# A change to a kernel

A Trainium2 kernel in raw Bass. Each change is traced through the code before it is run; then its result is given, and at the end why.

## The inputs

From the reference program:

~~~python
kernel_name = 'mk_adaln_ffn_d1_seqx_r8_d5fad7'
~~~

The reference program's inputs, by name, type and shape:

~~~text
x: float32 [16, 128, 128]
cond_64: float32 [16, 64]
mask_BxS_bf1: bool [16, 128]
L0_cond_g_norm: float32 [128]
L0_cond_Wq: float32 [128, 1024]
L0_cond_Wkv: float32 [128, 128]
L0_cond_q_scale: float32 [64]
L0_cond_k_scale: float32 [64]
L0_cond_null_attn_bias: float32 [16]
L0_cond_w0: float32 [1, 128]
L0_cond_b0: float32 [128]
L0_cond_g0: float32 [128]
L0_cond_w1: float32 [128, 128]
L0_cond_b1: float32 [128]
L0_cond_g1: float32 [128]
L0_cond_w2: float32 [128, 16]
L0_cond_b2: float32 [16]
L0_cond_Wout: float32 [1024, 128]
L0_cond_g_out: float32 [128]
L0_ffn_sg: float32 [352, 128]
L0_ffn_su: float32 [352, 128]
L0_ffn_sd: float32 [128, 352]
L0_ffn_rg: float32 [7, 352, 128]
L0_ffn_ru: float32 [7, 352, 128]
L0_ffn_rd: float32 [7, 128, 352]
L0_ffn_wr: float32 [7, 128]
L0_ffn_rb: float32 [7]
~~~

## The kernel

This version passes the check below. Parts that the changes do not touch are left out, as marked.

~~~python
from contextlib import ExitStack
import concourse.bass as bass
from concourse import mybir
ALU = mybir.AluOpType
ACT = mybir.ActivationFunctionType
AX_X = mybir.AxisListType.X
F32 = mybir.dt.float32
F32R = mybir.dt.float32r
I32 = mybir.dt.int32
U32 = mybir.dt.uint32
P = 128
NEG = -1e30
EPS = 1e-5
NORM_GUARD_SQ = 1e-24
RSQRT_MAGIC = float(0x5F3759DF)
def need(eng, sem, value):
    if not isinstance(value, int) or value > 0:
        eng.wait_ge(sem, value)
def adaln_ffn_kernel(nc: bass.Bass, x, cond, mask, g_norm, wq, wkv, q_scale, k_scale, null_bias, w0, b0, g0,
                     w1, b1, g1, w2, b2, wout, g_out, shared_gate, shared_up, shared_down, routed_gate, routed_up, routed_down, router_w, router_bias, out):
    NB, S, D = x.shape
    H = null_bias.shape[0]
    DH = cond.shape[1]
    HD = H * DH
    NE, I, _ = routed_gate.shape
    assert S == P and D == P and 2 * DH == P
    SCALE = 8.0
    KEYS = S + 1
    VW = DH + 1
    HC = 4
    NCH = H // HC
    QT = HD // P
    HALF = QT // 2
    STAGES = 4
    Y_FIRST = NB - STAGES
    PEEL = 4
    CHAIN = 11
    SMALL_DMAS, MLP_DMAS, EXPERT_DMAS = 4, 12, 5
    NULL_ROWS = 5 * H
    ICH = 3
    IC = -(-I // ICH)
    E = NE + 1
    EARLY = 4
    TOP = 2
    ROUTED = (TOP * NB * S + NE * (P - 1)) // P
    TILES = NB + ROUTED
    SHARE_AT, DEST_AT, ROW = D, D + 1, D + 2
    NOWHERE = 1 << 20
    RING = 4
    LAPS = (TILES - NB - RING) // RING
    ctx = ExitStack()
    with ctx:
        def sb(name, shape, dt=F32):
            return ctx.enter_context(nc.sbuf_tensor(name, shape, dt))
        def sem(name):
            return ctx.enter_context(nc.semaphore(name))
        def shared(tile, at, *shape, parts=P):
            n = 1
            for k in shape:
                n *= k
            dims = " ".join(f"d{k}" for k in range(len(shape)))
            return tile[0:parts, at:at + n].rearrange(f"p ({dims}) -> p {dims}", **{f"d{k}": v for k, v in enumerate(shape)})
        bank = [ctx.enter_context(nc.psum_tensor(f"bank{i}", [P, 512], F32)) for i in range(8)]
        bias_dram = nc.dram_tensor("bias_rows", (H, P, 2 * P), F32, kind="Internal").ap()
        sent_dram = nc.dram_tensor("sent_rows", (ROUTED * P, ROW), F32, kind="Internal").ap()
        result_dram = nc.dram_tensor("result_rows", (TOP * NB * S, D), F32, kind="Internal").ap()
# ... lines 67 to 73 left out
        gcol = sb("gcol", [P, 1])
        kq = sb("kq", [P, 3, DH])
        stat = sb("stat", [P, 8, 32])
        kraw = sb("kraw", [P, NB + 1, DH])
        KB = sb("KB", [P, NB, 2, KEYS])
        V1 = sb("V1", [P, NB, VW])
        NV = sb("NV", [NULL_ROWS, H, VW], F32R)
        bias = sb("bias", [P, H, KEYS])
        biasm_space = sb("biasm_space", [P, 2 * H * KEYS])
        BIASM_FREE = 2 * ICH * IC + 2 * ICH * P
        biasm = shared(biasm_space, 0, 2, H, KEYS)
        kdup = shared(biasm_space, 0, NB + 1, 2, DH)
        madd = sb("madd", [P, NB, KEYS])
        b2r = sb("b2r", [P, H])
        nullb = sb("nullb", [P, H])
        w2_sb = sb("w2_sb", [P, H])
        pos = sb("pos", [P, 1])
        bst = sb("bst", [P, 6])
        bmv = sb("bmv", [P, 2])
        brs = sb("brs", [P, 4])
        hrev = sb("hrev", [P, H])
        hrevT = sb("hrevT", [H, 2 * P])
        q_space = sb("q_space", [P, 2 * QT * P])
        qT = shared(q_space, 0, 2, QT * P)
        mlp_w = shared(q_space, 0, 1, P)
        mlp_r = shared(q_space, P, 5, P)
        hA = shared(q_space, 6 * P, P)
        hB = shared(q_space, 7 * P, P)
        sq = sb("sq", [P, QT * P])
        mask_u8 = sq[:, 0:NB * S // 4].bitcast(mask.dtype).rearrange("p (b s) -> p b s", b=NB)
        hsel = sb("hsel", [P, QT, H])
        rn = sb("rn", [P, 2, H])
        norm_in = sb("norm_in", [P, 2, 32])
        p_space = sb("p_space", [P, 2 * H * KEYS])
        Pb = shared(p_space, 0, 2, H, KEYS)
        squares = shared(p_space, 0, NB, D)
        ksq = shared(p_space, H * KEYS, NB + 1, DH)
        null_v = shared(biasm_space, (NB + 1) * 2 * DH, H, VW, parts=NULL_ROWS)
        mx = sb("mx", [P, 2, H])
        pT = sb("pT", [P, 2, HC * P])
        pnT = sb("pnT", [NULL_ROWS, P], F32R)
        pn3 = sb("pn3", [P, NULL_ROWS // H, H], F32R)
        inv_den = sb("inv_den", [P, HC])
        o_space = sb("o_space", [P, 2 * HD])
        o_sb = shared(o_space, 0, 2, HD)
        draw = shared(o_space, 0, 2, ICH * IC)
        oT_space = sb("oT_space", [P, 2 * QT * P])
        oT = shared(oT_space, 0, 2, QT * P)
        graw = shared(oT_space, 0, 2, 2, ICH, D, parts=IC)
        y_sb = xn
        y_squares = xnT[:, :].rearrange("p (b d) -> p b d", b=NB)
        send = (shared(p_space, 0, NB, ROW), shared(biasm_space, BIASM_FREE, NB, ROW))
        GH = sb("GH", [P, E, 2, I], F32R)
        GL = sb("GL", [P, E, 2, I], F32R)
        DT = sb("DT", [IC, E, ICH, D])
        YT = xnT
        yh = sb("yh", [P, 2, P], F32R)
        yl = sb("yl", [P, 2, P], F32R)
        act_sb = shared(sq, 0, 2, I)
        h_sb = shared(biasm_space, 0, 2, ICH * IC)
        hT = shared(biasm_space, 2 * ICH * IC, 2, ICH * P, parts=IC)
# ... lines 135 to 142 left out
        PAD = NB // 2
        EPAD = 4
        L = shared(o_space, 0, NB, NE)
# ... lines 146 to 159 left out
        before = shared(q_space, 2 * P, P)
        ones = shared(q_space, 3 * P, P)
        tile_float = shared(q_space, 4 * P + RING * ROW + 2 * ROUTED, ROUTED)
        TABLE = -(-ROUTED // RING) * RING + 2 * RING
# ... lines 164 to 170 left out
        gor = sb("gor", [P, D])
        dma_x, dma_wq, dma_small, dma_mask, dma_mlp, dma_wo, dma_wr = (sem(n) for n in (
            "dma_x", "dma_wq", "dma_small", "dma_mask", "dma_mlp", "dma_wo", "dma_wr"))
        dma_expert = [sem(f"dma_expert{i}") for i in range(2)]
        bias_stored, bias_loaded, out_stored = sem("bias_stored"), sem("bias_loaded"), sem("out_stored")
        const_made, pool_step, dve_step, act_step, pe_step = (sem(n) for n in (
            "const_made", "pool_step", "dve_step", "act_step", "pe_step"))
        mask_made, null_made, null_split, pn_high, pn_split = (sem(n) for n in (
            "mask_made", "null_made", "null_split", "pn_high", "pn_split"))
        expert_turned, expert_high, expert_low, expert_down = (sem(n) for n in (
            "expert_turned", "expert_high", "expert_low", "expert_down"))
        q_made, q_kept, q_squared, sumsq_made, rnorm_step, rnorm_made = (sem(n) for n in (
            "q_made", "q_kept", "q_squared", "sumsq_made", "rnorm_step", "rnorm_made"))
        biasm_made, scored, biased, maxed, shifted, exped = (sem(n) for n in (
            "biasm_made", "scored", "biased", "maxed", "shifted", "exped"))
        p_turned, p_kept, pn_turned, pn_kept, mixed, den_made, o_kept = (sem(n) for n in (
            "p_turned", "p_kept", "pn_turned", "pn_kept", "mixed", "den_made", "o_kept"))
        o_turned, oT_kept, y_made, y_kept = (sem(n) for n in ("o_turned", "oT_kept", "y_made", "y_kept"))
        yh_made, yl_made, gate_made, up_made, silu_made, h_made, h_turned, hT_kept, down_made, down_kept, fin_made = (
            sem(n) for n in ("yh_made", "yl_made", "gate_made", "up_made", "silu_made", "h_made", "h_turned",
                             "hT_kept", "down_made", "down_kept", "fin_made"))
        (rows_filled, rows_sent, sort_consts, load_made, ranks_made, table_made, row_index_made, send0_made, send1_made,
         tile_turned, dest_kept) = (sem(n) for n in (
             "rows_filled rows_sent sort_consts load_made ranks_made table_made row_index_made send0_made send1_made "
             "tile_turned dest_kept").split())
        rows_loaded = [sem(f"rows_loaded{m}") for m in range(RING)]
        result_sent = [sem(f"result_sent{m}") for m in range(RING)]
        result_loaded = [sem(f"result_loaded{g}") for g in range(NB // 4)]
        (mlp_normed, mlp_active, mlp_turned, mlp_kept, mlp_made, hrev_made, w_scaled, x_centred, x_squared, x_normed,
         x_turned, xT_kept, kv_made, k_kept, k_squared, k_normed, k_turned, kT_kept, kT_odd_kept, y_centred, y_squared, y_normed,
         y_turned, yT_kept, router_turned, router_kept, logits_made, gap_made, gap_exped) = (sem(n) for n in (
             "mlp_normed mlp_active mlp_turned mlp_kept mlp_made hrev_made w_scaled x_centred x_squared x_normed "
             "x_turned xT_kept kv_made k_kept k_squared k_normed k_turned kT_kept kT_odd_kept y_centred y_squared y_normed "
             "y_turned yT_kept router_turned router_kept logits_made gap_made gap_exped").split())
        block = ctx.enter_context(nc.Block())
        def spread(ap, n):
            return ap.unsqueeze(2).to_broadcast([ap.shape[0], ap.shape[1], n])
        def row(v, n=P):
            return bass.AP(v.tensor, v.offset, [[0, n], [1, v.shape[-1]]])
        def run_steps(eng, step):
            for t in range(PEEL):
                step(t, t % 2, lambda k, t=t: 0 <= t - k < NB)
            with eng.Fori(0, (NB - PEEL) // 2) as i:
                for p in range(2):
                    step(2 * i + (PEEL + p), p, lambda k: True)
            for t in range(NB, NB + STAGES):
                step(t, t % 2, lambda k, t=t: 0 <= t - k < NB)
        def turned_bank(t, c):
            return (5, 0, 1, 2)[c] if isinstance(t, int) and t == NB + 1 else 5
        def run_tiles(eng, step):
            def single(u):
                step(u, u % RING, u // RING, lambda k: None if not 0 <= u - k < TILES else
                     "shared" if u - k < NB else "routed")
            for u in range(RING):
# ... lines 225 to 235 left out
        def load_expert(sp, e, p):
            full = (ICH - 1) * IC
            if isinstance(e, int) and e == 0:
                ups, down = (shared_gate, shared_up), shared_down
            else:
                ups = tuple(w[bass.ds(e - 1, 1), :, :].rearrange("a i d -> (a i) d") for w in (routed_gate, routed_up))
                down = routed_down[bass.ds(e - 1, 1), :, :].rearrange("a h i -> (a h) i")
            for k, src in enumerate(ups):
                sp.dma_start(graw[:, p, k, 0:ICH - 1, :],
                             src[0:full, :].rearrange("(c p) d -> p c d", p=IC)).then_inc(dma_expert[p], 16)
                sp.dma_start(graw[0:I - full, p, k, ICH - 1, :], src[full:I, :]).then_inc(dma_expert[p], 16)
            sp.dma_start(draw[:, p, 0:I], down).then_inc(dma_expert[p], 16)
        @block.sync
        def _(sp):
# ... lines 250 to 254 left out
            sp.dma_start(kq[:, 1, :], row(k_scale)).then_inc(dma_small, 16)
            sp.dma_start(kraw[:, NB, :], row(cond[0, :])).then_inc(dma_small, 16)
            sp.dma_start(null_v[:, :, 0:DH], bass.AP(cond.tensor, cond[1, :].offset,
                                                     [[0, NULL_ROWS], [0, H], [1, DH]])).then_inc(dma_small, 16)
            for e in range(E):
                need(sp, expert_turned, 3 * (e - 1))
                load_expert(sp, e, e % 2)
            sp.wait_ge(const_made, 19)
            sp.dma_start(sent_dram.rearrange("(t p) c -> p t c", p=P),
                         fill_row[:, :].unsqueeze(1).to_broadcast([P, ROUTED, ROW])).then_inc(rows_filled, 16)
            def load_rows(r, m):
                sp.dma_start(rows_in[:, m, :], sent_dram[bass.ds(r * P, P), :]).then_inc(rows_loaded[m], 16)
# ... lines 267 to 286 left out
                             xs[:, 4 * g:4 * g + 4, :]).then_inc(out_stored, 16)
            sp.wait_ge(out_stored, 16 * (NB // 4))
        @block.gpsimd
        def _(pool):
            done = 0
            def own(ins):
                nonlocal done
                done += 1
                ins.then_inc(pool_step, 1)
                pool.wait_ge(pool_step, done)
            own(nc.gpsimd.memset(ident[:, :], 0.0))
            nc.gpsimd.affine_select(out=ident[:, :], in_=ident[:, :], compare_op=ALU.not_equal, fill=1.0, base=0,
                                    pattern=[[-1, P]], channel_multiplier=1).then_inc(const_made, 1)
            own(nc.gpsimd.memset(hsel[:, :, :], 1.0))
            own(nc.gpsimd.affine_select(out=hsel[:, :, :], in_=hsel[:, :, :], compare_op=ALU.is_ge, fill=0.0, base=0,
                                        pattern=[[2 * DH, QT], [-DH, H]], channel_multiplier=1))
            nc.gpsimd.affine_select(out=hsel[:, :, :], in_=hsel[:, :, :], compare_op=ALU.is_ge, fill=0.0, base=DH - 1,
                                    pattern=[[-2 * DH, QT], [DH, H]], channel_multiplier=-1).then_inc(const_made, 1)
            nc.gpsimd.iota(pos[:, :], pattern=[[0, 1]], base=P - 1, channel_multiplier=-1,
                           allow_small_or_imprecise_dtypes=True).then_inc(const_made, 1)
            nc.gpsimd.iota(iota7[:, :], pattern=[[1, NE]], base=0, channel_multiplier=0,
                           allow_small_or_imprecise_dtypes=True).then_inc(const_made, 1)
            nc.gpsimd.memset(V1[:, :, DH:VW], 1.0).then_inc(const_made, 1)
            nc.gpsimd.memset(draw[:, :, I:ICH * IC], 0.0).then_inc(const_made, 1)
            nc.gpsimd.memset(KB[:, :, :, :], 0.0).then_inc(const_made, 1)
            nc.gpsimd.memset(hrevT[:, P:2 * P], NEG).then_inc(const_made, 1)
            nc.gpsimd.memset(fill_row[:, 0:DEST_AT], 0.0).then_inc(const_made, 1)
            nc.gpsimd.memset(madd[:, :, S:KEYS], 0.0).then_inc(const_made, 1)
            nc.gpsimd.memset(null_v[:, :, DH:VW], 1.0).then_inc(const_made, 1)
            nc.gpsimd.memset(NV[:, :, :].bitcast(F32), 0.0).then_inc(const_made, 1)
            nc.gpsimd.memset(pn3[:, :, :].bitcast(F32), 0.0).then_inc(const_made, 1)
            nc.gpsimd.memset(fill_row[:, DEST_AT:ROW].bitcast(I32), NOWHERE).then_inc(const_made, 1)
            nc.gpsimd.iota(iota_tile[:, :], pattern=[[1, ROUTED]], base=0, channel_multiplier=0,
                           allow_small_or_imprecise_dtypes=True).then_inc(const_made, 1)
            nc.gpsimd.iota(dest[:, :, :], pattern=[[NB * S, TOP], [S, NB]], base=0, channel_multiplier=1).then_inc(const_made, 1)
            nc.gpsimd.memset(row_index[:, :, :], 0).then_inc(const_made, 1)
            nc.gpsimd.memset(dest_ring[:, :], 0).then_inc(const_made, 1)
            nc.gpsimd.memset(tile_expert[:, :], 1).then_inc(const_made, 1)
            pool.wait_ge(dma_wq, 48)
            nc.gpsimd.tensor_scalar(wkv_sb[:, :], wkv_sb[:, :], gcol[:, 0:1], None, ALU.mult).then_inc(w_scaled, 1)
            nc.gpsimd.tensor_scalar(wq_sb[:, :], wq_sb[:, :], gcol[:, 0:1], None, ALU.mult).then_inc(w_scaled, 1)
            pool.wait_ge(w_scaled, 2)
            pool.wait_ge(dma_small, 16 * SMALL_DMAS)
            pool.wait_ge(const_made, 19)
            for at in (0, 2 * H, 4 * H):
                rows = slice(at, at + H)
                nc.gpsimd.affine_select(out=null_v[rows, :, :], in_=null_v[rows, :, :], compare_op=ALU.is_equal, fill=0.0,
                                        base=0, pattern=[[-1, H], [0, VW]], channel_multiplier=1).then_inc(null_made, 1)
            pool.wait_ge(hrev_made, 1)
            pool.dma_start(bias_dram, hrevT[:, :].unsqueeze(1).to_broadcast([H, P, 2 * P])).then_inc(bias_stored, 16)
# ... lines 337 to 342 left out
            pool.wait_ge(dma_mlp, 16 * MLP_DMAS)
            def step(t, p, on):
                for c in range(NCH):
                    heads = slice(c * HC, (c + 1) * HC)
                    if on(1):
                        pool.wait_ge(maxed, NCH * (t - 1) + c + 1)
                        v = Pb[:, 1 - p, heads, :]
                        nc.gpsimd.tensor_tensor(v, v, spread(mx[:, 1 - p, heads], KEYS),
                                                ALU.subtract).then_inc(shifted, 1)
                    if on(0):
                        nc.gpsimd.tensor_tensor(biasm[:, p, heads, :], bias[:, heads, :],
                                                madd[:, bass.ds(t, 1), :].to_broadcast([P, HC, KEYS]),
                                                ALU.add).then_inc(biasm_made, 1)
# ... lines 356 to 361 left out
            nc.gpsimd.affine_select(out=before[:, :], in_=ones[:, :], compare_op=ALU.is_gt, fill=0.0, base=0,
                                    pattern=[[1, P]], channel_multiplier=-1).then_inc(sort_consts, 1)
            pool.wait_ge(sort_consts, 4)
            pool.wait_ge(y_normed, 2)
# ... lines 366 to 368 left out
            for k, made in ((0, send0_made), (1, send1_made)):
                pool.wait_ge(made, 3)
                for b in range(NB):
                    nc.gpsimd.indirect_dma_start(
                        out=sent_dram[:, :], out_offset=bass.IndirectOffsetOnAxis(ap=row_index[:, k, b:b + 1], axis=0),
                        in_=send[k][:, b, :], in_offset=None).then_inc(rows_sent, 16)
            def send_result(r, m):
                pool.wait_ge(down_kept, r + (NB + 1))
                nc.gpsimd.indirect_dma_start(
                    out=result_dram[:, :], out_offset=bass.IndirectOffsetOnAxis(ap=dest_ring[:, m:m + 1], axis=0),
                    in_=result[:, m, :], in_offset=None, bounds_check=TOP * NB * S - 1,
                    oob_is_err=False).then_inc(result_sent[m], 16)
            for r in range(ROUTED):
                send_result(r, r % RING)
        def keep_expert(act, e):
            for k in range(2):
                act.wait_ge(expert_turned, 3 * e + k + 1)
                nc.scalar.activation(GH[:, bass.ds(e, 1), k, :].rearrange("p a i -> p (a i)"), bank[5 + k][:, 0:I],
                                     ACT.Copy).then_inc(expert_high, 1)
            act.wait_ge(expert_turned, 3 * e + 3)
            nc.scalar.activation(DT[:, bass.ds(e, 1), :, :].rearrange("p a c d -> p (a c d)"),
                                 bank[5][0:IC, 0:ICH * P], ACT.Copy).then_inc(expert_down, 1)
        @block.scalar
        def _(act):
# ... lines 393 to 408 left out
            for g in range(NB // 4):
                act.wait_ge(x_turned, g + 1)
                nc.scalar.activation(xnT[:, g * 512:(g + 1) * 512], bank[g % 4][:, :], ACT.Copy).then_inc(xT_kept, 1)
            act.wait_ge(mlp_normed, 2)
            nc.scalar.activation(hA[:, :], hA[:, :], ACT.Silu).then_inc(mlp_active, 1)
            act.wait_ge(k_kept, 4)
            act.wait_ge(dma_small, 16 * SMALL_DMAS)
            nc.scalar.activation(ksq[:, :, :], kraw[:, :, :], ACT.Square).then_inc(k_squared, 1)
            keep_expert(act, 0)
            for g in range(1, NB // 4, 2):
# ... lines 419 to 426 left out
            def square_y(k):
                b = slice(0, Y_FIRST) if k == 0 else slice(Y_FIRST, NB)
                act.wait_ge(y_centred, k + 1)
                nc.scalar.activation(y_squares[:, b, :], y_sb[:, b, :], ACT.Square).then_inc(y_squared, 1)
            def step(t, p, on):
                q = 1 - p
                def keep_q(c):
                    if on(0):
                        half = slice(c * HALF * P, (c + 1) * HALF * P)
                        act.wait_ge(q_made, 2 * t + c + 1)
                        need(act, scored, NCH * (t - 1))
                        nc.scalar.activation(qT[:, p, half], bank[4][:, :], ACT.Copy).then_inc(q_kept, 1)
                        act.wait_ge(q_kept, 2 * t + c + 1)
                        need(act, sumsq_made, t)
                        nc.scalar.activation(sq[:, half], qT[:, p, half], ACT.Square).then_inc(q_squared, 1)
                def exp(c, back=1):
                    if on(back):
                        act.wait_ge(shifted, NCH * (t - back) + c + 1)
                        v = Pb[:, q if back == 1 else p, c * HC:(c + 1) * HC, :]
                        nc.scalar.activation(v, v, ACT.Exp).then_inc(exped, 1)
                def prepare(k):
                    if isinstance(t, int) and t < 2:
                        keep_expert(act, EARLY + 2 * t + k)
                def keep_pn():
                    if on(2):
                        act.wait_ge(pn_turned, t - 1)
                        need(act, mixed, NCH * (t - 2))
                        nc.scalar.activation(pnT[:, :], bank[7][0:NULL_ROWS, 0:P], ACT.Copy).then_inc(pn_kept, 1)
                def keep_pT(c):
                    if on(2):
                        n = NCH * (t - 2) + c
                        act.wait_ge(p_turned, n + 1)
                        need(act, mixed, n - 1)
                        nc.scalar.activation(pT[:, c % 2, :], bank[turned_bank(t, c)][:, :], ACT.Copy).then_inc(p_kept, 1)
                def keep_oT(c):
                    if on(3):
                        act.wait_ge(o_turned, 2 * (t - 3) + c + 1)
                        need(act, y_made, t - 3)
                        nc.scalar.activation(oT[:, q, c * HALF * P:(c + 1) * HALF * P], bank[4][:, :],
                                             ACT.Copy).then_inc(oT_kept, 1)
                exp(3, back=2)
                keep_q(0)
                keep_pn()
                keep_pT(0)
                prepare(0)
                keep_q(1)
                exp(0)
                keep_pT(1)
                exp(1)
                keep_pT(2)
                keep_oT(0)
                keep_pT(3)
                exp(2)
                keep_oT(1)
                prepare(1)
                if isinstance(t, int) and t == NB + 1:
                    square_y(0)
            run_steps(act, step)
            square_y(1)
            for g in range(NB // 4):
                act.wait_ge(y_turned, g + 1)
                nc.scalar.activation(YT[:, g * 512:(g + 1) * 512], bank[g % 4][:, :], ACT.Copy).then_inc(yT_kept, 1)
            act.wait_ge(y_normed, 2)
            nc.scalar.activation(send[1][:, :, 0:D], y_sb[:, :, :], ACT.Copy).then_inc(send1_made, 1)
            act.wait_ge(gap_made, 1)
            nc.scalar.activation(share[:, 1, :], share[:, 3, :], ACT.Exp).then_inc(gap_exped, 1)
            def step(u, m, lap, kind):
                if kind(3):
# ... lines 495 to 497 left out
                    nc.scalar.activation(hT[:, (m - 3) % 2, :], bank[4 + (m - 3) % 2][0:IC, 0:ICH * P],
                                         ACT.Copy).then_inc(hT_kept, 1)
                if kind(0):
                    need(act, up_made, u - 1)
                    if kind(0) == "shared":
                        src = YT[:, bass.ds(u * P, P)]
                    else:
                        act.wait_ge(tile_turned, u - (NB - 1))
                        src = bank[6][:, 0:P]
                    nc.scalar.activation(yh[:, m % 2, :], src, ACT.Copy).then_inc(yh_made, 1)
                if kind(1):
                    n = u - 1
# ... lines 510 to 514 left out
        def _(dve):
            done = 0
            def own(ins):
                nonlocal done
                done += 1
                ins.then_inc(dve_step, 1)
                dve.wait_ge(dve_step, done)
            def rsqrt(y, v, tmp, own):
                own(nc.vector.tensor_scalar(tmp.bitcast(I32), v.bitcast(I32), 1, None, ALU.logical_shift_right))
                own(nc.vector.tensor_scalar(y.bitcast(I32), tmp.bitcast(I32), -1.0, RSQRT_MAGIC, ALU.mult, ALU.add))
                for k in range(3):
                    own(nc.vector.tensor_tensor(tmp, y, y, ALU.mult))
                    own(nc.vector.scalar_tensor_tensor(tmp, tmp, -0.5, v, ALU.mult, ALU.mult))
                    last = nc.vector.scalar_tensor_tensor(y, tmp, 1.5, y, ALU.add, ALU.mult)
                    if k < 2:
                        own(last)
                return last
            def low_expert(e):
                for k in range(2):
                    dve.wait_ge(expert_high, 2 * e + k + 1)
                    nc.vector.tensor_tensor(GL[:, bass.ds(e, 1), k, :].rearrange("p a i -> p (a i)"),
                                            bank[5 + k][:, 0:I],
                                            GH[:, bass.ds(e, 1), k, :].rearrange("p a i -> p (a i)").bitcast(F32),
                                            ALU.subtract).then_inc(expert_low, 1)
            dve.wait_ge(dma_mask, 16)
            nc.vector.tensor_scalar(madd[:, :, 0:S], mask_u8[:, :, :], 1.0, -NEG, ALU.subtract, ALU.mult).then_inc(mask_made, 1)
            def layer_norm_small(g):
                own(nc.vector.bn_stats(bst[:, :], hA[:, :]))
                own(nc.vector.bn_aggr(bmv[:, :], bst[:, :]))
                own(nc.vector.tensor_scalar(brs[:, 0:1], bmv[:, 1:2], EPS, None, ALU.add))
                own(rsqrt(brs[:, 1:2], brs[:, 0:1], brs[:, 2:3], own))
                own(nc.vector.tensor_scalar(hA[:, :], hA[:, :], bmv[:, 0:1], brs[:, 1:2], ALU.subtract, ALU.mult))
                nc.vector.tensor_tensor(hA[:, :], hA[:, :], mlp_r[:, g, :], ALU.mult).then_inc(mlp_normed, 1)
# ... lines 548 to 556 left out
            dve.wait_ge(dma_mlp, 16 * MLP_DMAS)
            dve.wait_ge(const_made, 19)
            own(nc.vector.scalar_tensor_tensor(hA[:, :], mlp_r[:, 4, :], pos[:, 0:1], mlp_r[:, 0, :], ALU.mult, ALU.add))
            layer_norm_small(1)
# ... lines 561 to 570 left out
            for g in range(NB // 4):
                dve.wait_ge(kv_made, g + 1)
                kv = bank[g % 4][:, :].rearrange("p (b n) -> p b n", b=4)
                nc.vector.tensor_copy(kraw[:, 4 * g:4 * g + 4, :], kv[:, :, 0:DH])
                nc.vector.tensor_copy(V1[:, 4 * g:4 * g + 4, 0:DH], kv[:, :, DH:2 * DH]).then_inc(k_kept, 1)
            dve.wait_ge(mlp_turned, 2)
            nc.vector.tensor_copy(hB[:, :], bank[7][:, 0:P]).then_inc(mlp_kept, 1)
# ... lines 578 to 614 left out
            def y_part(k):
                return slice(0, Y_FIRST) if k == 0 else slice(Y_FIRST, NB)
            def centre_y(k):
                b = y_part(k)
                dve.wait_ge(y_kept, b.stop)
                own(nc.vector.tensor_reduce(ma[:, b], y_sb[:, b, :], AX_X, ALU.add))
                own(nc.vector.tensor_scalar(ma[:, b], ma[:, b], 1.0 / D, None, ALU.mult))
                nc.vector.tensor_tensor(y_sb[:, b, :], y_sb[:, b, :], spread(ma[:, b], D), ALU.subtract).then_inc(y_centred, 1)
            def scale_y(k):
                b = y_part(k)
                dve.wait_ge(y_squared, k + 1)
                own(nc.vector.tensor_reduce(va[:, b], y_squares[:, b, :], AX_X, ALU.add))
                own(nc.vector.tensor_scalar(va[:, b], va[:, b], 1.0 / D, EPS, ALU.mult, ALU.add))
                own(rsqrt(ra[:, b], va[:, b], ta[:, b], own))
                own(nc.vector.tensor_tensor(y_sb[:, b, :], y_sb[:, b, :], spread(ra[:, b], D), ALU.mult))
            def gain_y(k):
                b = y_part(k)
                nc.vector.tensor_tensor(y_sb[:, b, :], y_sb[:, b, :], gor[:, :].unsqueeze(1).to_broadcast([P, b.stop - b.start, D]),
                                        ALU.mult).then_inc(y_normed, 1)
            def step(t, p, on):
                q = 1 - p
                def scores(c):
                    if on(1):
                        n = NCH * (t - 1) + c
                        dve.wait_ge(scored, n + 1)
                        dve.wait_ge(biasm_made, n + 1)
                        if c == 0:
                            dve.wait_ge(rnorm_made, t)
                            need(dve, p_turned, NCH * (t - 2))
                            need(dve, pn_split, t - 2)
                            need(dve, shifted, NCH * (t - 2))
                        for k in range(HC):
                            h = c * HC + k
                            src = bank[2 * (c % 2) + k // 2][:, (k % 2) * KEYS:(k % 2 + 1) * KEYS]
                            last = nc.vector.scalar_tensor_tensor(Pb[:, q, h, :], src, rn[:, q, h:h + 1],
                                                                  biasm[:, q, h, :], ALU.mult, ALU.add)
                        last.then_inc(biased, 1)
                        dve.wait_ge(biased, n + 1)
                        nc.vector.tensor_reduce(mx[:, q, c * HC:(c + 1) * HC], Pb[:, q, c * HC:(c + 1) * HC, :],
                                                AX_X, ALU.max).then_inc(maxed, 1)
                def prepare(k):
                    if isinstance(t, int) and t < 2:
                        low_expert(EARLY + 2 * t + k)
                def split_pn():
                    if on(2):
                        dve.wait_ge(exped, NCH * (t - 1))
                        need(dve, pn_turned, t - 2)
                        nc.vector.tensor_copy(pn3[:, 0, :], Pb[:, p, :, S]).then_inc(pn_high, 1)
                        dve.wait_ge(pn_high, t - 1)
                        nc.vector.tensor_copy(pn3[:, 2, :], pn3[:, 0, :].bitcast(F32))
                        nc.vector.tensor_tensor(pn3[:, 4, :], Pb[:, p, :, S], pn3[:, 0, :].bitcast(F32),
                                                ALU.subtract).then_inc(pn_split, 1)
                def keep_o(c):
                    if on(2):
                        n = NCH * (t - 2) + c
                        dve.wait_ge(mixed, n + 1)
                        av = bank[6][:, 0:HC * VW].rearrange("p (h d) -> p h d", h=HC)
                        need(dve, o_kept, n)
                        nc.vector.reciprocal(inv_den[:, :], av[:, :, DH]).then_inc(den_made, 1)
                        dve.wait_ge(den_made, n + 1)
                        if isinstance(t, int) and t == 2:
                            dve.wait_ge(expert_turned, 3 * E)
                        if c == 0:
                            need(dve, o_turned, 2 * (t - 3))
                        nc.vector.tensor_tensor(o_sb[:, p, c * HC * DH:(c + 1) * HC * DH].rearrange("p (h d) -> p h d", h=HC),
                                                av[:, :, 0:DH], spread(inv_den[:, :], DH), ALU.mult).then_inc(o_kept, 1)
                def keep_y():
                    if on(4):
                        dve.wait_ge(y_made, t - 3)
                        nc.vector.tensor_copy(y_sb[:, bass.ds(t - 4, 1), :].rearrange("p a d -> p (a d)"),
                                              bank[7][:, 0:D]).then_inc(y_kept, 1)
                def norms():
                    if on(0):
                        links = 0
                        def link(ins):
                            nonlocal links
                            links += 1
                            ins.then_inc(rnorm_step, 1)
                            dve.wait_ge(rnorm_step, CHAIN * t + links)
                        dve.wait_ge(sumsq_made, t + 1)
                        link(nc.vector.tensor_scalar(norm_in[:, 0, 0:H], bank[7][:, 0:H], NORM_GUARD_SQ, None, ALU.max))
                        rsqrt(rn[:, p, :], norm_in[:, 0, 0:H], norm_in[:, 1, 0:H], link).then_inc(rnorm_made, 1)
                        assert links == CHAIN
                split_pn()
                if isinstance(t, int) and t == NB + 1:
                    centre_y(0)
                elif isinstance(t, int) and t == NB + 2:
                    scale_y(0)
                scores(0)
                scores(1)
                prepare(0)
                keep_o(0)
                keep_y()
                keep_o(1)
                scores(2)
                norms()
                keep_o(2)
                scores(3)
                keep_o(3)
                prepare(1)
                if isinstance(t, int) and t == NB + 2:
                    gain_y(0)
            run_steps(dve, step)
            centre_y(1)
            scale_y(1)
            gain_y(1)
            dve.wait_ge(router_turned, 1)
            nc.vector.tensor_copy(router_wT[:, 0:NE], bank[4][:, 0:NE]).then_inc(router_kept, 1)
            for k in range(TOP):
                nc.vector.tensor_copy(send[k][:, :, DEST_AT].bitcast(I32), dest[:, k, :]).then_inc((send0_made, send1_made)[k], 1)
            dve.wait_ge(logits_made, 1)
            own(nc.vector.tensor_tensor(L[:, :, :], bank[5][:, 0:NB * NE].rearrange("p (b e) -> p b e", b=NB),
                                        rbr[:, :].unsqueeze(1).to_broadcast([P, NB, NE]), ALU.add))
            for k in range(TOP):
                own(nc.vector.tensor_reduce(best[:, k, :], L[:, :, :], AX_X, ALU.max))
                own(nc.vector.tensor_tensor(equal[:, :, :], L[:, :, :], spread(best[:, k, :], NE), ALU.is_equal))
                own(nc.vector.scalar_tensor_tensor(equal[:, :, :], equal[:, :, :], -float(NE),
# ... lines 732 to 776 left out
            own(nc.vector.tensor_reduce(tile_float[:, :], passed[:, :, :], AX_X, ALU.add))
            nc.vector.tensor_scalar(tile_expert[:, RING:RING + ROUTED], tile_float[:, :], 1.0, None, ALU.add).then_inc(table_made, 1)
            own(nc.vector.memset(h_sb[:, :, I:ICH * IC], 0.0))
            def step(u, m, lap, kind):
# ... lines 781 to 824 left out
        def _(pe):
            def turn(out, in_):
                n = in_.shape[0]
                return nc.tensor.transpose(out, in_, ident[0:n, 0:n])
            def mm(out, a, b, start, stop):
                return nc.tensor.matmul(out, a, b, start=start, stop=stop, skip_group_check=True)
            def bias_layer(k, w):
                pe.wait_ge(mlp_active, k + 1)
                turn(bank[7][:, 0:P], hA[:, :]).then_inc(mlp_turned, 1)
                pe.wait_ge(mlp_kept, k + 1)
                mm(bank[7][:, 0:w.shape[1]], hB[:, :], w, True, True).then_inc(mlp_made, 1)
            pe.wait_ge(const_made, 19)
            pe.wait_ge(dma_mlp, 16 * MLP_DMAS)
            def expert(n):
                p, first = n % 2, n == 0
                pe.wait_ge(dma_expert[p], 16 * EXPERT_DMAS * (n // 2 + 1))
                for k in range(2):
                    if not first:
                        pe.wait_ge(expert_low, 2 * (n - 1) + k + 1)
                        pe.wait_ge(expert_down, n)
                    for c in range(ICH):
                        w = min(IC, I - c * IC)
                        last = turn(bank[5 + k][:, c * IC:c * IC + w], graw[0:w, p, k, c, :])
                    last.then_inc(expert_turned, 1)
                pe.wait_ge(expert_low, 2 * n + 1)
                for c in range(ICH):
                    last = turn(bank[5][0:IC, c * P:(c + 1) * P], draw[:, p, c * IC:(c + 1) * IC])
# ... lines 852 to 866 left out
            pe.wait_ge(mlp_kept, 3)
            turn(bank[7][0:H, 0:P], hrev[:, :]).then_inc(mlp_turned, 1)
            expert(0)
            pe.wait_ge(k_normed, 1)
# ... lines 871 to 882 left out
            def step(t, p, on):
# ... lines 884 to 886 left out
                def scores(c):
                    if on(1):
                        n = NCH * (t - 1) + c
                        pe.wait_ge(q_kept, 2 * t)
                        need(pe, biased, n - 1)
                        for k in range(2):
                            tile = 2 * c + k
                            last = mm(bank[2 * (c % 2) + k][:, 0:2 * KEYS], qT[:, q, tile * P:(tile + 1) * P],
                                      KB[:, bass.ds(t - 1, 1), :, :].rearrange("p a k n -> p (a k n)"), True, True)
                        last.then_inc(scored, 1)
                def queries(c):
                    if on(0):
                        if c == 0:
                            need(pe, oT_kept, 2 * (t - 3))
                        else:
                            pe.wait_ge(q_kept, 2 * t + 1)
                        for k in range(HALF):
                            tile = c * HALF + k
                            last = mm(bank[4][:, k * P:(k + 1) * P], wq_sb[:, tile * P:(tile + 1) * P],
                                      xnT[:, bass.ds(t * P, P)], True, True)
                        last.then_inc(q_made, 1)
                def prepare(k):
                    if isinstance(t, int) and t < 2:
                        expert(EARLY + 2 * t + k)
                def turn_pn():
                    if on(2):
                        pe.wait_ge(pn_split, t - 1)
                        need(pe, rnorm_made, min(t, NB) if isinstance(t, int) else t)
                        turn(bank[7][0:NULL_ROWS, 0:P], pn3[:, :, :].rearrange("p a h -> p (a h)").bitcast(F32)).then_inc(pn_turned, 1)
                def turn_p(c):
                    if on(2):
                        n = NCH * (t - 2) + c
                        pe.wait_ge(exped, n + 1)
                        at = turned_bank(t, c)
                        if at == 5:
                            need(pe, p_kept, n)
                        for k in range(HC):
                            last = turn(bank[at][:, k * P:(k + 1) * P], Pb[:, p, c * HC + k, 0:S])
                        last.then_inc(p_turned, 1)
                def mix(c):
                    if on(2):
                        n = NCH * (t - 2) + c
                        pe.wait_ge(p_kept, n + 1)
                        pe.wait_ge(pn_kept, t - 1)
                        need(pe, o_kept, n)
                        mm(bank[6][:, 0:HC * VW], pnT[:, :],
                           NV[:, c * HC:(c + 1) * HC, :].rearrange("p h d -> p (h d)"), True, False)
                        for k in range(HC):
                            last = mm(bank[6][:, k * VW:(k + 1) * VW], pT[:, c % 2, k * P:(k + 1) * P],
                                      V1[:, bass.ds(t - 2, 1), :].rearrange("p a d -> p (a d)"), False, k == HC - 1)
                        last.then_inc(mixed, 1)
                def project():
                    if on(4):
                        if not isinstance(t, int) or t - 2 < NB:
                            pe.wait_ge(pn_kept, t - 1)
                        pe.wait_ge(oT_kept, 2 * (t - 3))
                        for k in range(QT):
                            last = mm(bank[7][:, 0:D], oT[:, p, k * P:(k + 1) * P], wo_sb[:, k, :], k == 0, k == QT - 1)
                        last.then_inc(y_made, 1)
                def sum_squares():
                    if on(0):
                        pe.wait_ge(q_squared, 2 * t + 2)
                        need(pe, y_kept, t - 3)
                        if not isinstance(t, int) or t >= 2:
                            pe.wait_ge(pn_kept, t - 1)
                        for k in range(QT):
                            last = mm(bank[7][:, 0:H], sq[:, k * P:(k + 1) * P], hsel[:, k, :], k == 0, k == QT - 1)
                        last.then_inc(sumsq_made, 1)
                def turn_o(c):
                    if on(3):
                        if c == 0:
                            pe.wait_ge(o_kept, NCH * (t - 2))
                            pe.wait_ge(q_kept, 2 * t + 2 if not isinstance(t, int) or t < NB else 2 * NB)
                        need(pe, oT_kept, 2 * (t - 3) + c)
                        for k in range(HALF):
                            tile = c * HALF + k
                            last = turn(bank[4][:, k * P:(k + 1) * P], o_sb[:, q, tile * P:(tile + 1) * P])
                        last.then_inc(o_turned, 1)
                if isinstance(t, int) and t == NB + 1:
                    for c in range(NCH - 1):
                        turn_p(c)
                    turn_pn()
                    turn_p(NCH - 1)
                    mix(0)
                    mix(1)
                    project()
                    turn_o(0)
                    mix(2)
                    mix(3)
                    turn_o(1)
                    return
                scores(0)
                queries(0)
                turn_pn()
                turn_p(0)
                scores(1)
                prepare(0)
                queries(1)
                mix(0)
                turn_p(1)
                project()
                mix(1)
                scores(2)
                turn_p(2)
                sum_squares()
                mix(2)
                turn_o(0)
                turn_p(3)
                scores(3)
                mix(3)
                turn_o(1)
                prepare(1)
            run_steps(pe, step)
            turn(bank[4][:, 0:NE], router_sb[:, :]).then_inc(router_turned, 1)
            for b in range(NB):
                pe.wait_ge(y_normed, 1 if b < Y_FIRST else 2)
                last = turn(bank[b // 4][:, (b % 4) * P:(b % 4 + 1) * P], y_sb[:, b, :])
                if b % 4 == 3:
                    last.then_inc(y_turned, 1)
            pe.wait_ge(router_kept, 1)
            for b in range(NB):
                if b % 4 == 0:
                    pe.wait_ge(yT_kept, b // 4 + 1)
                last = mm(bank[5][:, b * NE:(b + 1) * NE], YT[:, b * P:(b + 1) * P], router_wT[:, 0:NE], True, True)
            last.then_inc(logits_made, 1)
            pe.wait_ge(load_made, 1)
            pe.wait_ge(sort_consts, 4)
            load_flat = load[:, :, :].rearrange("p b e -> p (b e)")
            mm(bank[6][:, 0:NB * NE], before[:, :], load_flat, True, True)
            mm(bank[7][:, 0:NB * NE], ones[:, :], load_flat, True, True).then_inc(ranks_made, 1)
            expert_of = {}
            expert_regs = [pe.alloc_register(f"expert_reg{k}") for k in range(2 * RING)]
            def step(u, m, lap, kind):
                if m == 0 and (not isinstance(u, int) or u >= NB) and kind(0) != "shared":
                    pe.load(expert_regs, tile_expert[0:1, bass.ds(u - NB, 2 * RING)])
                    for at in range(-3, RING - 1):
                        expert_of[at] = pe.snap(expert_regs[at + RING], min_val=1, max_val=NE)
                if kind(0) == "routed":
                    r = u - NB
                    pe.wait_ge(rows_loaded[m], 16 * (lap - NB // RING + 1))
                    pe.wait_ge(yl_made, u)
                    turn(bank[6][:, 0:P], rows_in[:, m, 0:D]).then_inc(tile_turned, 1)
                if kind(1):
                    n, q = u - 1, (m - 1) % 2
# ... lines 1031 to 1033 left out
                    for k, made in ((0, gate_made), (1, up_made)):
# ... lines 1035 to 1037 left out
                        mm(o, yh[:, q, :], low, False, False)
                        mm(o, yl[:, q, :], high, False, True).then_inc(made, 1)
                if kind(3):
                    n, q = u - 3, (m - 3) % 2
# ... lines 1042 to 1057 left out
_INS = ['x', 'cond_64', 'mask_BxS_bf1', 'L0_cond_g_norm', 'L0_cond_Wq', 'L0_cond_Wkv', 'L0_cond_q_scale',
# ... lines 1059 to 1061 left out
_OUTS = [((16, 128, 128), 'float32')]
def kernel(**inputs):
# ... lines 1064 to 1069 left out
    for name in _INS:
        a = _np.ascontiguousarray(inputs[name])
        arrays[f"in_{name}_dram"] = a
        args.append(nc.dram_tensor(f"in_{name}_dram", a.shape, _mybir.dt.from_np(a.dtype), kind="ExternalInput").ap())
    for i, (shape, dtype) in enumerate(_OUTS):
        dt = _mybir.dt.from_np(_np.dtype(dtype))
        args.append(nc.dram_tensor(f"out_{i}_dram", shape, dt, kind="ExternalOutput").ap())
# ... lines 1077 to 1081 left out
~~~

## The check

Each version is built for the chip and then run in the instruction-level simulator with its race detector on. The run must end, and the outputs must be finite and agree with the reference within bounds. A version can fail by a data race, a semaphore race, a deadlock, NaN or inf, wrong values, a read of memory that it has not written, or a refusal by the build. The simulator fills memory that was never written with NaN and refuses most reads of bytes that still belong to an earlier tile.

## Change 1, to the kernel above

~~~diff
--- before.py
+++ after.py
@@ -32,6 +32,7 @@
     QT = HD // P
     HALF = QT // 2
     STAGES = 4
+    GROUPS = 4
     Y_FIRST = NB - STAGES
     PEEL = 4
     CHAIN = 11
@@ -101,7 +102,8 @@
         hB = shared(q_space, 7 * P, P)
         sq = sb("sq", [P, QT * P])
         mask_u8 = sq[:, 0:NB * S // 4].bitcast(mask.dtype).rearrange("p (b s) -> p b s", b=NB)
-        hsel = sb("hsel", [P, QT, H])
+        hsel = sb("hsel", [P, QT // GROUPS, P // GROUPS])
+        sums_sb = kraw[:, 0:2, :].rearrange("p a d -> p (a d)")
         rn = sb("rn", [P, 2, H])
         norm_in = sb("norm_in", [P, 2, 32])
         p_space = sb("p_space", [P, 2 * H * KEYS])
@@ -189,6 +191,7 @@
         yh_made, yl_made, gate_made, up_made, silu_made, h_made, h_turned, hT_kept, down_made, down_kept, fin_made = (
             sem(n) for n in ("yh_made", "yl_made", "gate_made", "up_made", "silu_made", "h_made", "h_turned",
                              "hT_kept", "down_made", "down_kept", "fin_made"))
+        sums_kept, sums_turned = sem("sums_kept"), sem("sums_turned")
         (rows_filled, rows_sent, sort_consts, load_made, ranks_made, table_made, row_index_made, send0_made, send1_made,
          tile_turned, dest_kept) = (sem(n) for n in (
              "rows_filled rows_sent sort_consts load_made ranks_made table_made row_index_made send0_made send1_made "
@@ -299,9 +302,9 @@
                                     pattern=[[-1, P]], channel_multiplier=1).then_inc(const_made, 1)
             own(nc.gpsimd.memset(hsel[:, :, :], 1.0))
             own(nc.gpsimd.affine_select(out=hsel[:, :, :], in_=hsel[:, :, :], compare_op=ALU.is_ge, fill=0.0, base=0,
-                                        pattern=[[2 * DH, QT], [-DH, H]], channel_multiplier=1))
+                                        pattern=[[2 * DH, QT // GROUPS], [-DH, P // GROUPS]], channel_multiplier=1))
             nc.gpsimd.affine_select(out=hsel[:, :, :], in_=hsel[:, :, :], compare_op=ALU.is_ge, fill=0.0, base=DH - 1,
-                                    pattern=[[-2 * DH, QT], [DH, H]], channel_multiplier=-1).then_inc(const_made, 1)
+                                    pattern=[[-2 * DH, QT // GROUPS], [DH, P // GROUPS]], channel_multiplier=-1).then_inc(const_made, 1)
             nc.gpsimd.iota(pos[:, :], pattern=[[0, 1]], base=P - 1, channel_multiplier=-1,
                            allow_small_or_imprecise_dtypes=True).then_inc(const_made, 1)
             nc.gpsimd.iota(iota7[:, :], pattern=[[1, NE]], base=0, channel_multiplier=0,
@@ -458,6 +461,10 @@
                         act.wait_ge(p_turned, n + 1)
                         need(act, mixed, n - 1)
                         nc.scalar.activation(pT[:, c % 2, :], bank[turned_bank(t, c)][:, :], ACT.Copy).then_inc(p_kept, 1)
+                def keep_sums():
+                    if on(0):
+                        act.wait_ge(sumsq_made, t + 1)
+                        nc.scalar.activation(sums_sb[:, :], bank[7][:, 0:P], ACT.Copy).then_inc(sums_kept, 1)
                 def keep_oT(c):
                     if on(3):
                         act.wait_ge(o_turned, 2 * (t - 3) + c + 1)
@@ -466,14 +473,15 @@
                                              ACT.Copy).then_inc(oT_kept, 1)
                 exp(3, back=2)
                 keep_q(0)
+                keep_pT(0)
                 keep_pn()
-                keep_pT(0)
                 prepare(0)
                 keep_q(1)
                 exp(0)
                 keep_pT(1)
                 exp(1)
                 keep_pT(2)
+                keep_sums()
                 keep_oT(0)
                 keep_pT(3)
                 exp(2)
@@ -691,8 +699,10 @@
                             links += 1
                             ins.then_inc(rnorm_step, 1)
                             dve.wait_ge(rnorm_step, CHAIN * t + links)
-                        dve.wait_ge(sumsq_made, t + 1)
-                        link(nc.vector.tensor_scalar(norm_in[:, 0, 0:H], bank[7][:, 0:H], NORM_GUARD_SQ, None, ALU.max))
+                        dve.wait_ge(sums_turned, t + 1)
+                        sums = bank[7][:, P:2 * P].rearrange("p (j m) -> p j m", j=GROUPS)[:, :, 0:H // GROUPS]
+                        link(nc.vector.tensor_scalar(norm_in[:, 0, 0:H].rearrange("p (i j r) -> p i j r", j=GROUPS, r=2),
+                                                     sums.rearrange("p j (i r) -> p i j r", r=2), NORM_GUARD_SQ, None, ALU.max))
                         rsqrt(rn[:, p, :], norm_in[:, 0, 0:H], norm_in[:, 1, 0:H], link).then_inc(rnorm_made, 1)
                         assert links == CHAIN
                 split_pn()
@@ -707,8 +717,8 @@
                 keep_y()
                 keep_o(1)
                 scores(2)
+                keep_o(2)
                 norms()
-                keep_o(2)
                 scores(3)
                 keep_o(3)
                 prepare(1)
@@ -917,6 +927,9 @@
                     if on(2):
                         n = NCH * (t - 2) + c
                         pe.wait_ge(exped, n + 1)
+                        if isinstance(t, int) and t == 2 and c == 0:
+                            pe.wait_ge(expert_down, E)
+                            pe.wait_ge(expert_low, 2 * E)
                         at = turned_bank(t, c)
                         if at == 5:
                             need(pe, p_kept, n)
@@ -950,8 +963,14 @@
                         if not isinstance(t, int) or t >= 2:
                             pe.wait_ge(pn_kept, t - 1)
                         for k in range(QT):
-                            last = mm(bank[7][:, 0:H], sq[:, k * P:(k + 1) * P], hsel[:, k, :], k == 0, k == QT - 1)
+                            i, j = divmod(k, GROUPS)
+                            last = mm(bank[7][j * (P // GROUPS):(j + 1) * (P // GROUPS), 0:P], hsel[:, i, :],
+                                      sq[:, k * P:(k + 1) * P], i == 0, k >= QT - GROUPS)
                         last.then_inc(sumsq_made, 1)
+                def turn_sums():
+                    if on(0):
+                        pe.wait_ge(sums_kept, t + 1)
+                        turn(bank[7][:, P:2 * P], sums_sb[:, :]).then_inc(sums_turned, 1)
                 def turn_o(c):
                     if on(3):
                         if c == 0:
@@ -977,9 +996,9 @@
                     return
                 scores(0)
                 queries(0)
-                turn_pn()
                 turn_p(0)
                 scores(1)
+                turn_pn()
                 prepare(0)
                 queries(1)
                 mix(0)
@@ -991,6 +1010,7 @@
                 sum_squares()
                 mix(2)
                 turn_o(0)
+                turn_sums()
                 turn_p(3)
                 scores(3)
                 mix(3)
~~~

### Trace

1. The hunks, in order.
 - `GROUPS = 4`.
 - `hsel` becomes [P, 2, 32]; `sums_sb` names `kraw[:, 0:2, :]` as [P, 128].
 - New semaphores `sums_kept` and `sums_turned`.
 - The two `affine_select` patterns on `hsel` change.
 - ACT gains `keep_sums` (bank 7 to `sums_sb`), and `keep_pT(0)` moves ahead of `keep_pn`.
 - DVE `norms` reads bank 7 columns 128:256; `keep_o(2)` moves ahead of `norms`.
 - PE `turn_p` gains two waits at t=2, c=0.
 - `sum_squares` writes four partition groups; `turn_sums` is new.
 - `turn_pn` moves after `scores(1)`, and `turn_sums` sits after `turn_o(0)`.

2. Sizes: NB=16, S=D=128, DH=64. The calls c=0..3 with HC=4 give H=16, so HD=1024, QT=8, HALF=4, QT//GROUPS=2, P//GROUPS=32. `hsel` shrinks from 128 to 64 columns, so space falls. `kraw` is [P, 17, 64] and is declared earlier, so its slice 0:2 is 128 contiguous columns.

3. Does the new `hsel` select correctly? The conditions are p+128i-64m >= 0 and 63-128i+64m-p >= 0, so m = 2i + p//64. Both patterns count [2, 32], equal to the tile. All 64 columns are memset, and for m >= 4 they are zero. The `own` waits order the first two steps; the third raises `const_made`, so the total of 19 stands.

4. Mapping in `sum_squares`: k = 4i+j writes partitions 32j..32j+31, columns 0:128. Row 32j+2i+r holds head 8i+2j+r, because the old head was 2k+r. For k=5, i=1, j=1, rows 34 and 35 hold heads 10 and 11. After the transpose, column 128+32j+2i+r of a query's partition holds that head. `norms` views this as [P, i=2, j=4, r=2] and writes `(i j r)`, index 8i+2j+r. The values match head for head.

5. Does a later `start` wipe an earlier group's bits? Calls k=0..3 have i==0 and start; k=4..7 accumulate. The Trainium skill's page "PSUM — Partial Sum Buffer" says `first_mm` clears the bank only on the quadrants the matmul writes. Each j is exactly one quadrant, 0, 32, 64 or 96, so the four groups are independent. Each matmul writes all 32 rows, so 128×128 is fully defined when ACT reads it. A 32-column stationary operand at those output starts is a column tile; "TensorE: Matmul & The Clock Gate" lists 0/32/64/96 as legal.

6. Operands: `keep_sums` is ACT, fp32 PSUM to SBUF. `turn_sums` takes a [128,128] SBUF input to PSUM. `norms` has one PSUM input with three free dims and an output of the same shape. The link count is 1 + 10 = 11, equal to `CHAIN`.

7. Bank 7 in a middle trip, t=6.
 - `turn_pn` waits `rnorm_made` 6, which ends DVE's read in t=5.
 - ACT reads, raising `pn_kept` to 5; `project` waits `pn_kept` 5.
 - DVE `keep_y` raises `y_kept` to 3; `sum_squares` waits `y_kept` 3 and `pn_kept` 5.
 - ACT `keep_sums` waits `sumsq_made` 7; `turn_sums` waits `sums_kept` 7; `norms` waits `sums_turned` 7.
 No two engines overlap on the bank.
 First trips lack `turn_pn`. What holds `sum_squares(1)` behind `norms(0)`? PE `scores(2)` at t=1 has n=2 and waits `biased` 1, and DVE raises that only after `dve.wait_ge(rnorm_made, t)` with t=1. Closed. At t=16 no sums run; at t=17 `turn_pn` asks `rnorm_made` 16, and `pn_split` follows `keep_y` of t=16 on DVE.

8. Reuse of `sums_sb`: `keep_sums(t)` waits `sumsq_made` t+1, from a matmul issued after `turn_sums(t-1)`. The TensorE page states that matmuls complete in program order, so the older read is finished. Who used `kraw` before? DVE fills it, ACT squares it itself, and the key normalization reads it in left-out lines. PE passes `pe.wait_ge(k_normed, 1)` before its loop, hence before any `sumsq_made`. The exact last reader of `kraw` is in left-out lines; the printed lines show no use inside the loop.

9. Does moving `turn_pn` strip a wait from `turn_p(0)` or `scores(1)`?
 - At t=2 `turn_p(0)` writes bank 5, last used by expert 7 in step 1. `exped` 1 alone does not cover ACT's or DVE's reads there. The added `expert_down` E and `expert_low` 2E do: calls EARLY+2t+k end at 7, so E=8 with one and two increments each. Both are raised in step 1 by ACT and DVE, which PE does not block.
 - Later trips are held by `need(pe, p_kept, n)`.
 - `scores(1)` writes banks 2 and 3 and waits `biased` 4(t-1), all of the previous step.

10. Does the new order deadlock? In the middle trip:
 - ACT `keep_pT(0)` needs `turn_p(0)`, now before `turn_pn` on PE. `turn_p(0)` needs an exp of the previous step.
 - `split_pn` needs only `exp(3, back=2)`, first on ACT, so `turn_pn` and then `keep_pn` proceed.
 - `keep_sums` sits after `keep_pT(2)`; PE has `turn_p(2)` before `sum_squares`. Its `q_squared` comes from the earlier `keep_q(1)`.
 - `turn_sums` follows `mix(2)` and `turn_o(0)`. `mix(2)` needs `keep_o(1)` and `keep_pT(2)`, both earlier than the new waits.
 - DVE `keep_o(2)` needs `mix(2)`, before `turn_sums`; `norms` then needs `turn_sums`. `scores(3)` on PE needs `biased` of c=1 only.
 No cycle appears. In t=0 the queues pair off as expert 4, queries, sums, expert 5 on all three engines.

11. Step t=17 keeps its PE order: `turn_p(0..2)`, then `turn_pn`, with banks 5, 0, 1. ACT `keep_pT(0)` then `keep_pn` needs nothing after them. Is bank 0 free of DVE's `scores(2)` of t=16? PE `mix(3)` of t=16 waited for `keep_o(2)`, which still follows `scores(2)` on DVE. `turn_p(3)` into bank 2 follows `turn_pn`, whose `pn_split` follows all of step 16.

12. Moving `keep_o(2)` ahead of `norms` shares no buffer: `inv_den` and `o_sb` against `norm_in` and `rn[:, p]`. `scores(3)` reads `rn[:, q]`, the other slot.

13. Weighing: no fault was met. The riskiest new access is `turn_p(0)` into bank 5 at t=2, closed by `pe.wait_ge(expert_down, E)` and `pe.wait_ge(expert_low, 2 * E)`. The residual doubt is the hidden use of `kraw` and the builder's handling of fp32 column tiles. The forecast is that the version passes.

Verdict before the run: it passes the check (chance of passing: 86 in 100).

### Result

The version passed the check.

## Why change 1 passed

A near version failed with a data race:

~~~text
PsumBankConflict: PSUM bank conflict (core 0): Activation READ(bank5) and the earlier PE WRITE(bank5) both use PSUM bank 5, partitions 0-31, and nothing orders them: the earlier instruction is PE instruction #178 and engine Activation is only synchronized with PE instructions through #168.
Prior Instruction I-2944 :  PE Matmult out=[dt.float32@bank5_set+384:[[512, 128], [1, 128]]] in=[dt.float32@ident_set:[[128, 128], [1, 128]], dt.float32@p_space_set+387:[[4128, 128], [1, 128]]] start_tensor_calc=True stop_tensor_calc=True is_transpose=True tile_size=(128, 128) tile_position=(0, 0)  update:S[p_turned]++1
[cut]
~~~

From that version to this one:

~~~diff
--- before.py
+++ after.py
@@ -928,4 +928,7 @@
                         n = NCH * (t - 2) + c
                         pe.wait_ge(exped, n + 1)
+                        if isinstance(t, int) and t == 2 and c == 0:
+                            pe.wait_ge(expert_down, E)
+                            pe.wait_ge(expert_low, 2 * E)
                         at = turned_bank(t, c)
                         if at == 5:
~~~

The likeliest break is bank 5 at t=2. `expert(7)`, the last call of step 1, ends with transposes there for ACT (`keep_expert`) to copy into `DT`. The earlier reads of bank 5 by ACT and DVE are closed inside `expert(7)` by `pe.wait_ge(expert_low, 2 * n + 1)`. `turn_p(0)` then writes the same bank.

Its own waits do not cover that copy: `exped` 1 is raised by `exp(0)`, which precedes `prepare(1)` on ACT in step 1, and `need(pe, p_kept, n)` is empty at n=0.

In the kernel before the change, `turn_pn()` ran first. It waits `pn_split` 1. DVE raises that after `low_expert(7)` and after `exped` 4, which comes from `exp(3, back=2)`, issued on ACT after `keep_expert(7)`. The change moves `turn_pn` behind `turn_p(0)`, so that cover goes.

The two added waits replace it: E=8, so `expert_down` 8 and `expert_low` 16. The first closes the copy into `DT`; the second adds only DVE's read of bank 6, since PE has already waited for `expert_low` 15.

The near version lacks only them. Its message names PE #178, writing `bank5_set+384` and updating `p_turned`: the fourth transpose of `turn_p(0)`. The message does not print the ACT read. ACT is synchronized through #168, ten before #178, and at t=2 `scores(0)`, `queries(0)` and `turn_p(0)` issue 2 + 4 + 4 PE instructions, so #168 is the last of `expert(7)`; that fits the copy into `DT` in `keep_expert(7)`.

The rule comes from the message and the Trainium skill's PSUM page: two engines on one bank and quadrant must be ordered, and on the chip an overlap raises `PSUM_COLLISION`. No chip run was made.

The trace in hindsight. The forecast was right. Step 9 decided it: it asked what the move of `turn_pn` strips, found bank 5 at t=2, and closed it with the two added waits that the near version lacks. It also counted DVE's read of bank 5 among those the new waits must cover, but `expert(7)` had already waited for that read.

Step 10 has false words. "`split_pn` needs only `exp(3, back=2)`": it also has `need(dve, pn_turned, t - 2)`. "needs `biased` of c=1 only": `scores` also waits `q_kept` 2t. "on all three engines": DVE runs no queries, and PE runs `queries(0)` before expert 4. The extra waits are met in the previous step, so the absence of a cycle stands.

Step 8 rested on left-out lines for the last reader of `kraw`. The pass settles that doubt, and the builder's acceptance of the fp32 column tiles, for the checker only.

To carry over. When a PE call that carries a wait is moved behind another that writes a PSUM bank, list what that wait transitively covered, and check at the first trip, where `need` with 0 is empty, that every earlier reader of the bank is still waited for.
